# A change to a kernel

A Trainium2 kernel in raw Bass. Each change is traced through the code before it is run; then its result is given, and at the end why.

## The inputs

From the reference program:

~~~python
kernel_name = 'mk_prb_d1_jaxref_r4_a898a2'
~~~

The reference program's inputs, by name, type and shape:

~~~text
L0_attn_x: float32 [2, 1024, 1024]
L0_attn_wq: float32 [1024, 1024]
L0_attn_wk: float32 [1024, 1024]
L0_attn_wv: float32 [1024, 1024]
L0_attn_wo: float32 [1024, 1024]
L0_ffn_W_q: int32 [524288]
L0_ffn_scale: float32 [16384]
L0_ffn_zero: float32 [16384]
~~~

## The kernel

This version passes the check below. Parts that the changes do not touch are left out, as marked.

~~~python
from contextlib import ExitStack
import concourse.bass as bass
from concourse import mybir
F32 = mybir.dt.float32
F16 = mybir.dt.float16
I32 = mybir.dt.int32
ALU = mybir.AluOpType
ACT = mybir.ActivationFunctionType
AX = mybir.AxisListType
RMAX = bass.bass_isa.ReduceOp.max
P = 128
B, S, D = 2, 1024, 1024
H, HD = 32, 32
TOK = B * S
IC = D // P
TT = TOK // P
QT = S // P
PAIRS = B * H
GROUP = 64
NG = D // GROUP
VW = 2 * HD + 1
# ... lines 22 to 29 left out
BLOCKS = [(j, t) for j in KEY_ORDER for t in range(j, QT)]
SLOT = {jt: n for n, jt in enumerate(BLOCKS)}
UNIT = 4
UNITS = len(BLOCKS) // UNIT
CHUNK = 3
CHUNKS = UNITS // CHUNK
CW = CHUNK * UNIT * P
DIAGONALS = [[(0, 8, 2)], [(15, 1, 1), (16, 6, 2)], [(24, 8, 2), (29, 1, 1)]]
SEGMENTS = [(t, 0, 512, False) for t in range(4, QT)] + \
           [(t, 0, (t + 1) * P, True) for t in range(4)] + \
           [(t, 512, (t - 3) * P, True) for t in range(4, QT)]
NSEG = len(SEGMENTS)
# ... lines 42 to 50 left out
def wait(eng, sem, value):
    if isinstance(value, int) and value <= 0:
        return
    eng.wait_ge(sem, value)
def held(eng, value):
    return value if isinstance(value, int) else eng.snap(value)
def build(nc, x, wq, wk, wv, wo, w_packed, w_scale, w_zero, cos_t, sin_t, out):
# ... lines 58 to 61 left out
    o_scr = nc.dram_tensor("o_scr", (B * IC, P, 2, S), F16, kind="Internal").ap()
    x_tiles = x.rearrange("b (t p) d -> (b t) p d", p=P)
    out_tiles = out.rearrange("b (t p) d -> (b t) p d", p=P)
    with ExitStack() as whole:
        def sb(ctx, name, shape, dt):
            return ctx.enter_context(nc.sbuf_tensor(name, shape, dt))
        def sem(name):
            return whole.enter_context(nc.semaphore(name))
        banks = [whole.enter_context(nc.psum_tensor(f"bank{i}", [P, 512], F32)) for i in range(8)]
        ident = sb(whole, "ident", [P, P], F16)
# ... lines 72 to 77 left out
        ffn_scale = sb(whole, "ffn_scale", [P, 1], F32)
        xnT_h = sb(whole, "xnT_h", [P, IC, TOK], F16)
        xnT_l = sb(whole, "xnT_l", [P, IC, TOK], F16)
        def pow2_scales(dve, chain, c0, c1):
            cs = slice(c0, c1)
# ... lines 83 to 89 left out
        with step1:
# ... lines 91 to 134 left out
            with nc.Block("norm_v") as block:
                @block.sync
                def _(sp):
# ... lines 138 to 142 left out
                    wait(sp, s_wh, IC)
                    wait(sp, s_wl, IC)
# ... lines 145 to 153 left out
                def _(pool):
                    pool.memset(ident[:], 0.0).then_inc(s_id, 1)
# ... lines 156 to 158 left out
                    for k in range(2):
                        for h in range(GT):
                            pool.memset(v_st[:, k, :, (h + 1) * VW - 1:(h + 1) * VW], 1.0).then_inc(s_id, 1)
# ... lines 162 to 174 left out
                def _(act):
                    act.wait_ge(s_wup, 1)
                    for c in range(IC):
                        act.activation(wv_h[:, c, :], w_raw[:, c, :], ACT.Copy, scale=w_up[:, 2:3]).then_inc(s_wh, 1)
                    def v_high(t):
                        for n in range(2):
# ... lines 181 to 184 left out
                            act.activation(v_st[:, k, 16 * n:16 * n + 16, r * VW:r * VW + HD],
                                           banks[4 + 2 * (t % 2) + n][:].rearrange("p (h d) -> p h d", d=HD),
                                           ACT.Copy, scale=V_SCALE).then_inc(s_vh, 1)
                    for it in range(NT1):
# ... lines 189 to 191 left out
                        for r in range(GT):
# ... lines 193 to 197 left out
                            act.activation(xnT_h[:, :, t * P:(t + 1) * P],
                                           banks[0 + 2 * (t % 2)][:].bitcast(F16).rearrange("p (c s) -> p c s", s=P),
                                           ACT.Copy).then_inc(s_th, 1)
# ... lines 201 to 204 left out
                def _(dve):
                    done = [0]
                    def chain(ins):
                        done[0] += 1
                        ins.then_inc(s_chain, 1)
# ... lines 210 to 215 left out
                    def split_wv():
# ... lines 217 to 220 left out
                        for c in range(IC):
                            dve.wait_ge(s_wh, c + 1)
                            nc.vector.scalar_tensor_tensor(wv_l[:, c, :], w_raw[:, c, :], w_up[:, 2:3], wv_h[:, c, :],
                                                           ALU.mult, ALU.subtract).then_inc(s_wl, 1)
                    def v_low(t):
                        for n in range(2):
                            dve.wait_ge(s_vh, 2 * t + n + 1)
                            k, r = (t // GT) % 2, t % GT
                            nc.vector.scalar_tensor_tensor(
                                v_st[:, k, 16 * n:16 * n + 16, r * VW + HD:r * VW + 2 * HD],
                                banks[4 + 2 * (t % 2) + n][:].rearrange("p (h d) -> p h d", d=HD), V_SCALE,
                                v_st[:, k, 16 * n:16 * n + 16, r * VW:r * VW + HD],
                                ALU.mult, ALU.subtract).then_inc(s_vl, 1)
# ... lines 234 to 241 left out
                    for it in range(NT1):
                        dve.wait_ge(s_x[it % 2], 16 * (it // 2 + 1))
                        for r in range(GT):
                            for k in range(2):
                                ins = nc.vector.bn_stats(stats[:, r, k, :], xt[:, it % 2, r, 512 * k:512 * k + 512])
                        chain(ins)
                        for r in range(GT):
                            ins = nc.vector.bn_aggr(mv[:, r, :], stats[:, r, :, :].rearrange("p a b -> p (a b)"))
                        chain(ins)
# ... lines 251 to 264 left out
                        for r in range(GT):
# ... lines 266 to 270 left out
                            nc.vector.tensor_tensor(xl[:, t % 2], xt[:, it % 2, r], xh[:, t % 2],
                                                    ALU.subtract).then_inc(s_xl, 1)
                            dve.wait_ge(s_tr, 2 * t + 2)
                            nc.vector.tensor_copy(xnT_l[:, :, t * P:(t + 1) * P],
                                                  banks[1 + 2 * (t % 2)][:].bitcast(F16).rearrange("p (c s) -> p c s", s=P)
# ... lines 276 to 281 left out
                    for w in range(3):
                        ins = nc.vector.tensor_reduce(wmx[:, 13 + w:14 + w], wmx[:, 4 * w:4 * w + 4], AX.X, ALU.max)
                    ins.then_inc(s_bgm, 1)
                    dve.wait_ge(s_all4, 1)
                    for src, dst in ((13, 0), (14, 1), (15, 3)):
                        chain(nc.vector.tensor_copy(w_absmax[:, dst:dst + 1], wmx[:, src:src + 1]))
# ... lines 288 to 295 left out
                def _(pe):
                    pe.wait_ge(s_id, 2)
                    def v_product(t):
                        if t == 0:
                            pe.wait_ge(s_wh, IC)
                            pe.wait_ge(s_wl, IC)
                        pe.wait_ge(s_th, t + 1)
                        pe.wait_ge(s_tl, t + 1)
                        for n in range(2):
                            wait(pe, s_vl, 2 * (t - 2) + n + 1)
                            acc = banks[4 + 2 * (t % 2) + n]
                            cols = slice(512 * n, 512 * n + 512)
                            for c in range(IC):
                                hi, lo = xnT_h[:, c, t * P:(t + 1) * P], xnT_l[:, c, t * P:(t + 1) * P]
                                pe.matmul(acc[:], hi, wv_h[:, c, cols], start=(c == 0), stop=False)
                                pe.matmul(acc[:], hi, wv_l[:, c, cols], start=False, stop=False)
                                ins = pe.matmul(acc[:], lo, wv_h[:, c, cols], start=False, stop=(c == IC - 1))
                            ins.then_inc(s_v, 1)
                    for t in range(TT):
                        for part, ready, read, bank in ((xh, s_xh, s_th, 0), (xl, s_xl, s_tl, 1)):
                            pe.wait_ge(ready, t + 1)
                            wait(pe, read, t - 1)
                            dst = banks[bank + 2 * (t % 2)][:].bitcast(F16)
                            for c in range(IC):
                                ins = pe.transpose(dst[:, c * P:(c + 1) * P], part[:, t % 2, c * P:(c + 1) * P], ident[:])
                            ins.then_inc(s_tr, 1)
# ... lines 322 to 325 left out
        with step2:
            HG = 8
            NGRP = H // HG
            raw = sb(step2, "qk_raw", [P, 2, IC, 256], F32)
            wh = sb(step2, "qk_wh", [P, 2, IC, 2, P], F16)
            wl = sb(step2, "qk_wl", [P, 2, IC, 2, P], F16)
# ... lines 332 to 349 left out
            with nc.Block("qk") as block:
                @block.sync
                def _(sp):
# ... lines 353 to 355 left out
                    def load(g):
                        for w in range(2):
                            if not isinstance(g, int) or g > 0:
# ... lines 359 to 363 left out
                def chunk_out(eng, g, w, tc, part, ab, src):
                    scr = q_scr if w == 0 else k_scr
                    dst = scr[tc // 2, :, part, 16 * ab:16 * ab + 16, 512 * (tc % 2):512 * (tc % 2) + 512]
                    return eng.dma_start(dst[bass.ds(g * HG, HG)].rearrange("h i s -> h i s"), src)
                @block.gpsimd
                def _(pool):
                    def group(g):
                        for w in range(2):
                            for tc in range(TC):
# ... lines 373 to 376 left out
                                if m >= 2 or not isinstance(g, int):
                                    wait(pool, s_rl, 2 * (n - 1))
                                nc.gpsimd.tensor_tensor(rot[:, k, 0], prod[:, k, 0], prod[:, k, 1], ALU.subtract).then_inc(s_rot, 1)
# ... lines 380 to 384 left out
                def _(act):
                    def group(g):
                        first = isinstance(g, int)
                        for w in range(2):
                            wait(act, s_raw[w], 16 * (g + 1))
                            if not first:
                                wait(act, s_ps, (g - 1) * CH + (w + 1) * TC)
                            for ab in range(2):
                                act.activation(wh[:, w, :, ab, :], raw[:, w].rearrange("p c (m a) -> p a c m", a=2)[:, ab],
                                               ACT.Copy, scale=w_up[:, w:w + 1]).then_inc(s_qwh, 1)
                        for w in range(2):
                            for tc in range(TC):
# ... lines 397 to 399 left out
                                for ab in range(2):
                                    wait(act, s_rot, 2 * n + ab + 1)
                                    if ab == 0 and (m >= 2 or not first):
                                        wait(act, s_st[k], 64 * (g * (CH // 2) + m // 2))
                                    act.activation(rh[:, k, ab], rot[:, k, ab], ACT.Copy).then_inc(s_rh, 1)
                                wait(act, s_rl, 2 * (n + 1))
                                wait(act, s_rh, 2 * (n + 1))
                                for part, src in ((0, rh), (1, rl)):
                                    for ab in range(2):
                                        chunk_out(act, g, w, tc, part, ab, src[:, k, ab]).then_inc(s_st[k], 16)
# ... lines 410 to 415 left out
                def _(dve):
                    def group(g):
                        first = isinstance(g, int)
                        if first:
                            dve.wait_ge(s_tab, 32)
                        for w in range(2):
                            for ab in range(2):
                                wait(dve, s_qwh, 4 * g + 2 * w + ab + 1)
                                for c4 in range(2):
                                    cs = slice(4 * c4, 4 * c4 + 4)
                                    ins = nc.vector.scalar_tensor_tensor(
                                        wl[:, w, cs, ab, :], raw[:, w, cs].rearrange("p c (m a) -> p a c m", a=2)[:, ab],
                                        w_up[:, w:w + 1], wh[:, w, cs, ab, :], ALU.mult, ALU.subtract)
                            ins.then_inc(s_qwl, 1)
                        def rotate(m):
# ... lines 431 to 433 left out
                            if m >= 2 or not first:
# ... lines 435 to 437 left out
                            even, odd = banks[2 * k][:], banks[2 * k + 1][:]
# ... lines 439 to 442 left out
                        def low(m):
                            k = m % 2
                            n = g * CH + m
                            for ab in range(2):
                                wait(dve, s_rh, 2 * n + ab + 1)
                                nc.vector.tensor_tensor(rl[:, k, ab], rot[:, k, ab], rh[:, k, ab],
                                                        ALU.subtract).then_inc(s_rl, 1)
                        for m in range(CH):
                            rotate(m)
                            if m >= 1:
                                low(m - 1)
                        low(CH - 1)
# ... lines 455 to 458 left out
                def _(pe):
                    def group(g):
                        first = isinstance(g, int)
                        for w in range(2):
                            wait(pe, s_qwh, 4 * g + 2 * w + 2)
                            wait(pe, s_qwl, 2 * g + w + 1)
                            for tc in range(TC):
# ... lines 466 to 468 left out
                                if m >= 2 or not first:
                                    wait(pe, s_pr, n - 1)
                                for ab in range(2):
                                    acc = banks[2 * k + ab]
                                    for c in range(IC):
                                        hi = xnT_h[:, c, 512 * tc:512 * tc + 512]
                                        lo = xnT_l[:, c, 512 * tc:512 * tc + 512]
                                        pe.matmul(acc[:], wh[:, w, c, ab], hi, start=(c == 0), stop=False)
                                        pe.matmul(acc[:], wh[:, w, c, ab], lo, start=False, stop=False)
                                        ins = pe.matmul(acc[:], wl[:, w, c, ab], hi, start=False, stop=(c == IC - 1))
                                ins.then_inc(s_ps, 1)
# ... lines 480 to 482 left out
        step3_to_5(nc, whole, sb, sem, banks, ident, xnT_h, xnT_l, w_absmax, w_up, w_down, pow2_scales,
                   exp_scale, attn_scale, ffn_scale, q_scr, k_scr, v_scr, y_scr, o_scr, x_tiles, out_tiles,
                   wo, w_packed, w_scale, w_zero)
def step3_to_5(nc, whole, sb, sem, banks, ident, xnT_h, xnT_l, w_absmax, w_up, w_down, pow2_scales,
               exp_scale, attn_scale, ffn_scale, q_scr, k_scr, v_scr, y_scr, o_scr, x_tiles, out_tiles,
               wo, w_packed, w_scale, w_zero):
    wfT_h = sb(whole, "wfT_h", [P, IC, D], F16)
    wfT_l = sb(whole, "wfT_l", [P, IC, D], F16)
    step3 = ExitStack()
    with step3:
# ... lines 493 to 513 left out
        with nc.Block("unpack") as block:
# ... lines 515 to 527 left out
            def _(act):
                act.wait_ge(s_fu, 1)
                for t in range(OT):
                    wait(act, s_ft, 2 * (t - 1))
                    act.activation(wf_h[:, t % 2], wf[:, t], ACT.Copy, scale=w_up[:, 4:5]).then_inc(s_fh, 1)
                    act.wait_ge(s_ft, 2 * t + 1)
                    act.activation(wfT_h[:, :, t * P:(t + 1) * P],
                                   banks[2 * (t % 2)][:].bitcast(F16).rearrange("p (c s) -> p c s", s=P),
                                   ACT.Copy).then_inc(s_fth, 1)
            @block.vector
            def _(dve):
                done = [0]
                def chain(ins):
                    done[0] += 1
                    ins.then_inc(s_fc, 1)
                    dve.wait_ge(s_fc, done[0])
                dve.wait_ge(s_zs, 32)
                for t in range(OT):
# ... lines 546 to 553 left out
                    for a in range(2):
                        ins = nc.vector.tensor_tensor(pairs[:, a], nib[:, k, a].rearrange("p (g m) -> p g m", g=NG), zero,
                                                      ALU.subtract)
                    chain(ins)
# ... lines 558 to 563 left out
                nc.vector.tensor_scalar(ffn_scale[:], w_down[:, 4:5], 1.0 / XN_SCALE, None, ALU.mult).then_inc(s_fu, 1)
                for t in range(OT):
                    dve.wait_ge(s_fh, t + 1)
                    wait(dve, s_ft, 2 * (t - 1))
                    nc.vector.scalar_tensor_tensor(wf_l[:, t % 2], wf[:, t], w_up[:, 4:5], wf_h[:, t % 2],
                                                   ALU.mult, ALU.subtract).then_inc(s_fl, 1)
                    dve.wait_ge(s_ft, 2 * t + 2)
                    nc.vector.tensor_copy(wfT_l[:, :, t * P:(t + 1) * P],
                                          banks[1 + 2 * (t % 2)][:].bitcast(F16).rearrange("p (c s) -> p c s", s=P)
                                          ).then_inc(s_ftl, 1)
            @block.tensor
            def _(pe):
                for t in range(OT):
                    for part, ready, read, bank in ((wf_h, s_fh, s_fth, 0), (wf_l, s_fl, s_ftl, 1)):
                        pe.wait_ge(ready, t + 1)
                        wait(pe, read, t - 1)
                        dst = banks[bank + 2 * (t % 2)][:].bitcast(F16)
                        for c in range(IC):
                            ins = pe.transpose(dst[:, c * P:(c + 1) * P], part[:, t % 2, c * P:(c + 1) * P], ident[:])
                        ins.then_inc(s_ft, 1)
    step4 = ExitStack()
    with step4:
        KR = 3 * HD
        q_st = sb(step4, "q_st", [P, 4, S], F16)
        k_st = sb(step4, "k_st", [P, 4, S], F16)
        v_st = sb(step4, "v_in", [P, 4, 2, 4 * VW], F16)
        p32 = sb(step4, "p32", [P, UNITS * 512], F32)
        p_h = sb(step4, "p_h", [P, 2, UNITS * 512], F16)
        p_l = sb(step4, "p_l", [P, 2, UNITS * 512], F16)
        neg_id = sb(step4, "neg_id", [P, P], mybir.dt.bfloat16)
        past = sb(step4, "past", [P, 2, P], mybir.dt.bfloat16)
        mx = sb(step4, "mx", [P, NSEG], F32)
        nm = sb(step4, "nm", [P, 2, QT], F32)
        m_row = sb(step4, "m_row", [P, 2 * QT], F16)
        mT = sb(step4, "mT", [2 * QT, 2, P], F16)
        c32 = sb(step4, "c32", [P, QT, VW], F32)
        rsum = sb(step4, "rsum", [P, QT], F32)
        osum = sb(step4, "osum", [P, QT, HD], F32)
        o32 = sb(step4, "o32", [P, QT, 4, HD], F32)
        o_h = sb(step4, "o_h", [P, QT * P], F16)
        o_l = sb(step4, "o_l", [P, QT * P], F16)
# ... lines 605 to 611 stand in the diff
        s_a = sem("score_segment_ready")
        s_max = sem("segment_max_ready")
        s_mc = sem("max_small_done")
        s_mr = sem("max_columns_ready")
        s_mt = sem("max_transposed")
        s_mcp = sem("max_rows_ready")
        s_b = sem("scoresT_unit_ready")
        s_exp = sem("probs_unit_ready")
        s_hi = sem("probs_high_ready")
        s_lo = sem("probs_low_dve_ready")
        s_lop = sem("probs_low_pool_ready")
        s_pv = sem("pv_tile_ready")
        s_c = sem("pv_half_copied")
        s_nc = sem("norm_small_done")
        s_norm = sem("head_normalised")
        s_oh = sem("o_high_ready")
        s_ol = sem("o_low_ready")
        s_ot = sem("o_transposed")
        s_oth = sem("oT_high_stored")
        s_otl = sem("oT_low_stored")
        s_ow = sem("oT_written")
        s_f = sem("ffn_half_ready")
        s_fe = sem("ffn_half_added")
        s_xf = [sem(f"x_half_loaded{k}") for k in range(2)]
        s_yw = [sem(f"y_half_written{k}") for k in range(2)]
        GROUPS = PAIRS // 4
        def rounds(eng, body):
            body(0, True, False)
            with eng.Fori(1, GROUPS - 1) as i:
                body(i, False, False)
            body(GROUPS - 1, False, True)
        with nc.Block("attention") as block:
            @block.sync
            def _(sp):
                def load_pair(i, j):
                    g, k = i + j // 4, j % 4
                    n = held(sp, 4 * i + j)
                    if not (isinstance(i, int) and n < 4):
                        wait(sp, s_pv, QT * (n - 3))
                    q_all = q_scr.rearrange("b h r d s -> (b h) (r d) s")[bass.ds(n, 1)].rearrange("a r s -> (a r) s")
                    k_all = k_scr.rearrange("b h r d s -> (b h) (r d) s")[bass.ds(n, 1)].rearrange("a r s -> (a r) s")
                    sp.dma_start(q_st[0:2 * HD, k], q_all).then_inc(s_ld[k], 16)
                    sp.dma_start(q_st[2 * HD:KR, k], q_all[0:HD]).then_inc(s_ld[k], 16)
                    sp.dma_start(k_st[0:HD, k], k_all[0:HD]).then_inc(s_ld[k], 16)
                    sp.dma_start(k_st[HD:KR, k], k_all).then_inc(s_ld[k], 16)
                    v_all = v_scr.rearrange("b h t p c -> (b h) t p c")[bass.ds(n, 1)].rearrange("a t p c -> p (a t) c")
                    sp.dma_start(v_st[:, k], v_all).then_inc(s_ld[k], 16)
                def max_rows(i, j):
                    n = 4 * i + j
                    wait(sp, s_mcp, n + 1)
                    for r in range(2):
                        sp.dma_start(q_st[KR + r:KR + r + 1, j % 4, :].rearrange("a (t s) -> a t s", s=P),
                                     mT[r * QT:(r + 1) * QT, j % 2, :]).then_inc(s_mrow[j % 4], 16)
                def ffn_half(i, hf):
                    cs = slice(512 * hf, 512 * hf + 512)
                    last = i if hf == 0 else held(sp, i - 1)
                    nxt = held(sp, last + 1)
                    store = not (isinstance(last, int) and last < 0)
                    load = not (isinstance(nxt, int) and nxt >= GROUPS)
                    if store:
                        wait(sp, s_fe, 2 * last + hf + 1)
                    for what in (("load", "store") if hf == 0 else ("store", "load")):
                        if what == "store" and store:
                            sp.dma_start(y_scr[bass.ds(last, 1), :, cs].rearrange("a p c -> (a p) c"),
                                         y_st[:, cs]).then_inc(s_yw[hf], 16)
                        if what == "load" and load:
                            sp.dma_start(xf[:, cs], x_tiles[bass.ds(nxt, 1), :, cs].rearrange("a p c -> (a p) c")
                                         ).then_inc(s_xf[hf], 16)
                load_pair(0, 0)
                load_pair(0, 1)
                sp.dma_start(xf[:, 0:512], x_tiles[0, :, 0:512]).then_inc(s_xf[0], 16)
                max_rows(0, 0)
                def body(i, first, last):
                    for j in range(4):
                        if not (last and j >= 2):
                            load_pair(i, j + 2)
                        if j == 0:
# ... lines 689 to 697 stand in the diff
                    g = held(sp, g)
                    count = held(sp, g + 1)
                    wait(sp, s_oth, count)
                    wait(sp, s_otl, count)
                    sp.dma_start(o_scr[bass.ds(g, 1)].rearrange("a p r s -> (a p) r s"), oT_s[:]).then_inc(s_ow, 16)
                rounds(sp, body)
                ffn_half(GROUPS, 1)
                store_group(GROUPS - 1)
                sp.wait_ge(s_ow, 16 * GROUPS)
                for hf in range(2):
                    sp.wait_ge(s_yw[hf], 16 * GROUPS)
            @block.gpsimd
            def _(pool):
                pool.memset(neg_id[:], 0.0).then_inc(s_const, 1)
                pool.memset(past[:], MASKED).then_inc(s_const, 1)
                pool.wait_ge(s_const, 2)
                pool.affine_select(out=neg_id[:], in_=neg_id[:], compare_op=ALU.not_equal, fill=-MASKED,
                                   base=0, pattern=[[-1, P]], channel_multiplier=1).then_inc(s_const, 1)
                for side in range(2):
                    sign = 1 - 2 * side
                    pool.affine_select(out=past[:, side], in_=past[:, side], compare_op=ALU.is_gt, fill=0.0, base=0,
# ... lines 719 to 733 stand in the diff
                    n = 4 * i + j
# ... lines 735 to 764 stand in the diff
                            if u % CHUNK == 0:
# ... lines 766 to 772 stand in the diff
                            if c == 0:
# ... lines 774 to 784 stand in the diff
                            exps(u)
# ... lines 786 to 808 stand in the diff
                    wait(dve, s_max, NSEG * (n + 1))
                    nc.vector.tensor_copy(nm[:, 0, 0:4], mx[:, 4:8])
                    nc.vector.tensor_tensor(nm[:, 0, 4:8], mx[:, 0:4], mx[:, 8:12], ALU.max).then_inc(s_mc, 1)
                    wait(dve, s_mc, 3 * n + 1)
                    nc.vector.tensor_scalar(nm[:, 1], nm[:, 0], -MAX_SCALE, None, ALU.mult).then_inc(s_mc, 1)
                    wait(dve, s_mc, 3 * n + 2)
                    wait(dve, s_mt, n)
                    nc.vector.tensor_copy(m_row[:, 0:QT], nm[:, 1]).then_inc(s_mc, 1)
                    wait(dve, s_mc, 3 * n + 3)
                    nc.vector.tensor_tensor(m_row[:, QT:2 * QT], nm[:, 1], m_row[:, 0:QT], ALU.subtract).then_inc(s_mr, 1)
                def low(i, j, c):
                    n = 4 * i + j
                    cs = slice(c * CW, (c + 1) * CW - POOL_W)
                    wait(dve, s_hi, CHUNKS * n + c + 1)
                    nc.vector.tensor_tensor(p_l[:, j % 2, cs], p32[:, cs], p_h[:, j % 2, cs], ALU.subtract).then_inc(s_lo, 1)
                def normalise(i, j):
                    n = 4 * i + j
                    wait(dve, s_c, 2 * n + 2)
                    nc.vector.reciprocal(rsum[:], c32[:, :, 2 * HD])
                    nc.vector.tensor_tensor(osum[:], c32[:, :, 0:HD], c32[:, :, HD:2 * HD], ALU.add).then_inc(s_nc, 1)
# ... lines 829 to 849 stand in the diff
                max_columns(0, 0)
# ... lines 851 to 883 stand in the diff
                def segment(i, j, s):
                    n, k = 4 * i + j, j % 4
# ... lines 886 to 903 stand in the diff
                                        q_st[0:KR + 2, k, t * P:(t + tiles) * P], start=True, stop=not diagonal)
# ... lines 905 to 941 stand in the diff
                    if j % 2 == 0:
                        wait(pe, s_fe, 2 * i + hf)
# ... lines 944 to 987 stand in the diff
        wo_h = sb(step5, "wo_h", [P, IC, D], F16)
        wo_l = sb(step5, "wo_l", [P, IC, D], F16)
        y_in = sb(step5, "y_in", [P, 2, D], F32)
        y_out = sb(step5, "y_out", [P, 2, D], F32)
        oT = (xnT_h, xnT_l)
        s_wo = [sem(f"wo_loaded{c}") for c in range(4)]
        s_oT = [sem(f"oT_loaded{c}") for c in range(4)]
        s_woh = sem("wo_high_ready")
        s_wol = sem("wo_low_ready")
        s_y = [sem(f"y_loaded{k}") for k in range(2)]
        s_op = sem("out_product_ready")
        s_add = sem("out_added")
        s_out = [sem(f"out_written{k}") for k in range(2)]
        with nc.Block("project") as block:
            @block.sync
            def _(sp):
                view = wo.rearrange("(c p) n -> p c n", p=P)
                for c in range(4):
                    sp.dma_start(wo_raw[:, 2 * c:2 * c + 2, :], view[:, 2 * c:2 * c + 2, :]).then_inc(s_wo[c], 16)
                for c in range(4):
                    for r in range(2):
                        src = o_scr[IC * (c // 2):IC * (c // 2 + 1), :, r, 512 * (c % 2):512 * (c % 2) + 512]
                        sp.dma_start(oT[r][:, :, 512 * c:512 * c + 512], src.rearrange("c p s -> p c s")).then_inc(s_oT[c], 16)
                for k in range(2):
                    sp.dma_start(y_in[:, k], y_scr[k]).then_inc(s_y[k], 16)
                def body(i, last):
                    for k in range(2):
                        t = held(sp, 2 * i + k)
                        ahead = held(sp, t + 2)
                        wait(sp, s_add, 2 * t + 2)
                        sp.dma_start(out_tiles[bass.ds(t, 1)].rearrange("a p d -> (a p) d"), y_out[:, k]).then_inc(s_out[k], 16)
                        if not last:
                            sp.dma_start(y_in[:, k], y_scr[bass.ds(ahead, 1)].rearrange("a p d -> (a p) d")).then_inc(s_y[k], 16)
# ... lines 1021 to 1026 left out
            def _(act):
                for c in range(IC):
                    act.wait_ge(s_wo[c // 2], 16)
                    act.activation(wo_h[:, c, :], wo_raw[:, c, :], ACT.Copy, scale=w_up[:, 3:4]).then_inc(s_woh, 1)
            @block.vector
            def _(dve):
                for c in range(IC):
                    dve.wait_ge(s_woh, c + 1)
                    nc.vector.scalar_tensor_tensor(wo_l[:, c, :], wo_raw[:, c, :], w_up[:, 3:4], wo_h[:, c, :],
                                                   ALU.mult, ALU.subtract).then_inc(s_wol, 1)
                def body(i, first):
                    for k in range(2):
                        t = 2 * i + k
                        for n in range(2):
                            cs = slice(512 * n, 512 * n + 512)
                            wait(dve, s_op, 2 * t + n + 1)
                            if n == 0:
                                wait(dve, s_y[k], 16 * (i + 1))
                                if not first:
                                    wait(dve, s_out[k], 16 * i)
                            nc.vector.scalar_tensor_tensor(y_out[:, k, cs], banks[2 * k + n][:], attn_scale[:],
                                                           y_in[:, k, cs], ALU.mult, ALU.add).then_inc(s_add, 1)
# ... lines 1049 to 1052 left out
            def _(pe):
                pe.wait_ge(s_woh, IC)
                pe.wait_ge(s_wol, IC)
                for c in range(4):
                    pe.wait_ge(s_oT[c], 32)
                def body(i, first):
                    for k in range(2):
                        t = 2 * i + k
                        for n in range(2):
                            if not first:
                                wait(pe, s_add, 2 * (t - 2) + n + 1)
                            acc = banks[2 * k + n]
                            cs = slice(512 * n, 512 * n + 512)
                            at = bass.ds(t * P, P)
                            for c in range(IC):
                                pe.matmul(acc[:], oT[0][:, c, at], wo_h[:, c, cs], start=(c == 0), stop=False)
                                pe.matmul(acc[:], oT[0][:, c, at], wo_l[:, c, cs], start=False, stop=False)
                                ins = pe.matmul(acc[:], oT[1][:, c, at], wo_h[:, c, cs], start=False, stop=(c == IC - 1))
                            ins.then_inc(s_op, 1)
# ... lines 1072 to 1096 left out
~~~

## The check

Each version is built for the chip and then run in the instruction-level simulator with its race detector on. The run must end, and the outputs must be finite and agree with the reference within bounds. A version can fail by a data race, a semaphore race, a deadlock, NaN or inf, wrong values, a read of memory that it has not written, or a refusal by the build. The simulator fills memory that was never written with NaN and refuses most reads of bytes that still belong to an earlier tile.

## Change 1, to the kernel above

~~~diff
--- before.py
+++ after.py
@@ -605,7 +605,10 @@
         oT_s = sb(step4, "oT_s", [P, 2, QT * P], F16)
         xf = sb(step4, "xf", [P, D], F32)
         y_st = sb(step4, "y_st", [P, D], F32)
-        POOL_W = 5 * P
+        POOL_W = 8 * P
+        a_bank = [banks[0], banks[1], banks[5]]
+        b_bank = [banks[2], banks[3], banks[7]]
+        turn_bank, ffn_bank = banks[4], banks[6]
         s_ld = [sem(f"qkv_loaded{k}") for k in range(4)]
         s_const = sem("constants_ready")
         s_mrow = [sem(f"max_rows_loaded{k}") for k in range(4)]
@@ -689,9 +692,8 @@
                             ffn_half(i, 1)
                         if j == 2:
                             ffn_half(i, 0)
-                        if j == 2:
-                            if not first:
-                                store_group(i - 1)
+                        if j == 3 and not first:
+                            store_group(i - 1)
                         if not (last and j == 3):
                             max_rows(i, j + 1)
                 def store_group(g):
@@ -719,15 +721,23 @@
                                        pattern=[[sign, P]], channel_multiplier=-sign).then_inc(s_const, 1)
                 pool.wait_ge(s_const, 5)
                 pool.memset(k_st[KR:KR + 2, :, :], 1.0 / MAX_SCALE).then_inc(s_const, 1)
+                def group_low(i):
+                    wait(pool, s_oh, i)
+                    wait(pool, s_ot, 2 * (i - 1))
+                    nc.gpsimd.tensor_tensor(o_l[:], o32[:].rearrange("p t h d -> p (t h d)"), o_h[:],
+                                            ALU.subtract).then_inc(s_ol, 1)
                 def body(i, first, last):
                     for j in range(4):
                         n = 4 * i + j
+                        if j == 1 and not first:
+                            group_low(i)
                         for c in range(CHUNKS):
                             cs = slice((c + 1) * CW - POOL_W, (c + 1) * CW)
                             wait(pool, s_hi, CHUNKS * n + c + 1)
                             nc.gpsimd.tensor_tensor(p_l[:, j % 2, cs], p32[:, cs], p_h[:, j % 2, cs],
                                                     ALU.subtract).then_inc(s_lop, 1)
                 rounds(pool, body)
+                group_low(GROUPS)
             @block.scalar
             def _(act):
                 def copy_rows(i, j):
@@ -735,30 +745,29 @@
                     wait(act, s_mt, n + 1)
                     if not (isinstance(i, int) and n < 2):
                         wait(act, s_mrow[(j - 2) % 4], 32 * (i + (j - 2) // 4 + 1))
-                    act.activation(mT[:, j % 2, :], banks[7][0:2 * QT].bitcast(F16)[:, 0:P], ACT.Copy).then_inc(s_mcp, 1)
+                    act.activation(mT[:, j % 2, :], turn_bank[0:2 * QT].bitcast(F16)[:, 0:P], ACT.Copy).then_inc(s_mcp, 1)
                 def copy_pv(i, j, half):
                     n = 4 * i + j
                     wait(act, s_pv, QT * n + 4 * (half + 1))
                     if half == 0:
                         wait(act, s_norm, n)
                     act.activation(c32[:, 4 * half:4 * half + 4, :].rearrange("p t c -> p (t c)"),
-                                   banks[4 + half][:, 0:4 * VW], ACT.Copy).then_inc(s_c, 1)
-                def group_high(i, j):
-                    g = i - 1
+                                   turn_bank[:, 0:4 * VW], ACT.Copy).then_inc(s_c, 1)
+                def group_high(i):
                     wait(act, s_norm, 4 * i)
-                    wait(act, s_ot, 2 * g)
+                    wait(act, s_ot, 2 * (i - 1))
                     act.activation(o_h[:], o32[:].rearrange("p t h d -> p (t h d)"), ACT.Copy).then_inc(s_oh, 1)
-                def group_high_out(i):
-                    g = i - 1
-                    wait(act, s_ot, 2 * g + 1)
-                    wait(act, s_ow, 16 * g)
-                    act.activation(oT_s[:, 0], banks[7][:].bitcast(F16), ACT.Copy).then_inc(s_oth, 1)
+                def group_out(i, part):
+                    wait(act, s_ot, 2 * (i - 1) + part + 1)
+                    if part == 0:
+                        wait(act, s_ow, 16 * (i - 1))
+                    act.activation(oT_s[:, part], turn_bank[:].bitcast(F16), ACT.Copy).then_inc((s_oth, s_otl)[part], 1)
                 copy_rows(0, 0)
                 def body(i, first, last):
                     for j in range(4):
                         n = 4 * i + j
                         if j == 1 and not first:
-                            group_high(i, j)
+                            group_high(i)
                         def exps(u):
                             c = u // CHUNK
                             wait(act, s_b, UNITS * n + u + 1)
@@ -766,7 +775,7 @@
                                 wait(act, s_hi, CHUNKS * (n - 1) + c + 1)
                                 wait(act, s_lo, CHUNKS * (n - 1) + c + 1)
                                 wait(act, s_lop, CHUNKS * (n - 1) + c + 1)
-                            act.activation(p32[:, 512 * u:512 * u + 512], banks[2 + (u + j) % 2][:], ACT.Exp,
+                            act.activation(p32[:, 512 * u:512 * u + 512], b_bank[u % 3][:], ACT.Exp,
                                            scale=exp_scale[:]).then_inc(s_exp, 1)
                         def high(c):
                             wait(act, s_exp, UNITS * n + CHUNK * (c + 1))
@@ -774,11 +783,12 @@
                                 wait(act, s_pv, QT * (n - 1))
                             act.activation(p_h[:, j % 2, c * CW:(c + 1) * CW], p32[:, c * CW:(c + 1) * CW],
                                            ACT.Copy).then_inc(s_hi, 1)
-                        for u in range(3):
-                            exps(u)
+                        exps(0)
+                        exps(1)
+                        if j in (2, 3) and not first:
+                            group_out(i, j - 2)
+                        exps(2)
                         high(0)
-                        if j == 1 and not first:
-                            group_high_out(i)
                         if not (first and j == 0):
                             copy_pv(i, j - 1, 0)
                         for u in range(3, 6):
@@ -786,23 +796,25 @@
                         high(1)
                         if not (first and j == 0):
                             copy_pv(i, j - 1, 1)
-                        for u in range(6, 9):
-                            exps(u)
-                        high(2)
+                        exps(6)
+                        exps(7)
                         if not (last and j == 3):
                             copy_rows(i, j + 1)
+                        exps(8)
+                        high(2)
                 rounds(act, body)
                 copy_pv(GROUPS - 1, 3, 0)
                 copy_pv(GROUPS - 1, 3, 1)
-                group_high(GROUPS, 1)
-                group_high_out(GROUPS)
+                group_high(GROUPS)
+                group_out(GROUPS, 0)
+                group_out(GROUPS, 1)
             @block.vector
             def _(dve):
                 def seg_max(i, j, s):
                     n = 4 * i + j
                     t, k0, w, diagonal = SEGMENTS[s]
                     wait(dve, s_a, NSEG * n + s + 1)
-                    src = banks[s % 2][:, 0:w]
+                    src = a_bank[s % 3][:, 0:w]
                     nc.vector.tensor_reduce(mx[:, s:s + 1], src, AX.X, ALU.max).then_inc(s_max, 1)
                 def max_columns(i, j):
                     n = 4 * i + j
@@ -829,21 +841,12 @@
                     wait(dve, s_nc, n + 1)
                     nc.vector.tensor_tensor(o32[:, :, j % 4, :], osum[:], rsum[:].unsqueeze(2).to_broadcast([P, QT, HD]),
                                             ALU.mult).then_inc(s_norm, 1)
-                def group_low(i):
-                    wait(dve, s_oh, i)
-                    nc.vector.tensor_tensor(o_l[:], o32[:].rearrange("p t h d -> p (t h d)"), o_h[:],
-                                            ALU.subtract).then_inc(s_ol, 1)
-                def group_low_out(i):
-                    g = i - 1
-                    wait(dve, s_ot, 2 * i)
-                    wait(dve, s_ow, 16 * g)
-                    nc.vector.tensor_copy(oT_s[:, 1], banks[7][:].bitcast(F16)).then_inc(s_otl, 1)
                 def ffn_add(i, hf):
                     cs = slice(512 * hf, 512 * hf + 512)
                     wait(dve, s_f, 2 * i + hf + 1)
                     wait(dve, s_xf[hf], 16 * (i + 1))
                     wait(dve, s_yw[hf], 16 * i)
-                    nc.vector.scalar_tensor_tensor(y_st[:, cs], banks[6][:], ffn_scale[:], xf[:, cs],
+                    nc.vector.scalar_tensor_tensor(y_st[:, cs], ffn_bank[:], ffn_scale[:], xf[:, cs],
                                                    ALU.mult, ALU.add).then_inc(s_fe, 1)
                 for s in range(NSEG):
                     seg_max(0, 0, s)
@@ -851,33 +854,25 @@
                 def body(i, first, last):
                     for j in range(4):
                         ahead = not (last and j == 3)
-                        if j == 1 and not first:
-                            group_low(i)
+                        if not (first and j == 0):
+                            low(i, j - 1, 2)
                         if j in (0, 2) and not (first and j == 0):
                             ffn_add(i - 1 if j == 0 else i, 1 if j == 0 else 0)
-                        for s in range(0, 4):
-                            if ahead:
+                        if ahead:
+                            for s in range(0, 6):
                                 seg_max(i, j + 1, s)
                         low(i, j, 0)
-                        if j == 1 and not first:
-                            group_low_out(i)
-                        for s in range(4, 8):
-                            if ahead:
+                        if ahead:
+                            for s in range(6, NSEG):
                                 seg_max(i, j + 1, s)
-                        low(i, j, 1)
-                        for s in range(8, NSEG):
-                            if ahead:
-                                seg_max(i, j + 1, s)
-                        if ahead:
                             max_columns(i, j + 1)
                         if not (first and j == 0):
                             normalise(i, j - 1)
-                        low(i, j, 2)
+                        low(i, j, 1)
                 rounds(dve, body)
+                low(GROUPS - 1, 3, 2)
                 ffn_add(GROUPS - 1, 1)
                 normalise(GROUPS - 1, 3)
-                group_low(GROUPS)
-                group_low_out(GROUPS)
             @block.tensor
             def _(pe):
                 pe.wait_ge(s_const, 6)
@@ -886,18 +881,18 @@
                     t, k0, w, diagonal = SEGMENTS[s]
                     if s == 0:
                         wait(pe, s_ld[k], 80 * (i + j // 4 + 1))
-                    wait(pe, s_max, NSEG * n + s - 1)
-                    ins = pe.matmul(banks[s % 2][:, 0:w], q_st[0:KR, k, t * P:(t + 1) * P], k_st[0:KR, k, k0:k0 + w],
+                    wait(pe, s_max, NSEG * n + s - 2)
+                    ins = pe.matmul(a_bank[s % 3][:, 0:w], q_st[0:KR, k, t * P:(t + 1) * P], k_st[0:KR, k, k0:k0 + w],
                                     start=True, stop=not diagonal)
                     if diagonal:
-                        ins = pe.matmul(banks[s % 2][:, w - P:w], neg_id[:], past[:, 0], start=False, stop=True)
+                        ins = pe.matmul(a_bank[s % 3][:, w - P:w], neg_id[:], past[:, 0], start=False, stop=True)
                     ins.then_inc(s_a, 1)
                 def unit(i, j, u):
                     n, k = 4 * i + j, j % 4
                     if u == 0:
                         wait(pe, s_mrow[k], 32 * (i + 1))
-                    wait(pe, s_exp, UNITS * n + u - 1)
-                    acc = banks[2 + (u + j) % 2]
+                    wait(pe, s_exp, UNITS * n + u - 2)
+                    acc = b_bank[u % 3]
                     for col, kt, t, tiles in unit_runs(u):
                         diagonal = t == kt
                         ins = pe.matmul(acc[:, col:col + tiles * P], k_st[0:KR + 2, k, kt * P:(kt + 1) * P],
@@ -905,37 +900,38 @@
                         if diagonal:
                             ins = pe.matmul(acc[:, col:col + P], neg_id[:], past[:, 1], start=False, stop=True)
                     ins.then_inc(s_b, 1)
-                def pv(i, j, t):
+                def pv(i, j, t, group_before=None):
                     n, k = 4 * i + j, j % 4
+                    if t in (0, 3):
+                        chunks = CHUNKS * n + (2 if t == 0 else 3)
+                        wait(pe, s_hi, chunks)
+                        wait(pe, s_lo, chunks)
+                        wait(pe, s_lop, chunks)
                     if t == 0:
-                        wait(pe, s_hi, CHUNKS * (n + 1))
-                        wait(pe, s_lo, CHUNKS * (n + 1))
-                        wait(pe, s_lop, CHUNKS * (n + 1))
-                    if t % 4 == 0:
-                        wait(pe, s_c, 2 * (n - 1) + t // 4 + 1)
-                    acc = banks[4 + t // 4][:, (t % 4) * VW:(t % 4 + 1) * VW]
+                        if group_before is None:
+                            wait(pe, s_mcp, n + 3 if not (isinstance(n, int) and n == PAIRS - 1) else PAIRS)
+                        else:
+                            wait(pe, (s_oth, s_otl)[group_before], i)
+                    if t == 4:
+                        wait(pe, s_c, 2 * n + 1)
+                    acc = turn_bank[:, (t % 4) * VW:(t % 4 + 1) * VW]
                     for kt in range(t + 1):
                         at = SLOT[(kt, t)] * P
                         v = v_st[:, k, kt // 4, (kt % 4) * VW:(kt % 4 + 1) * VW]
                         pe.matmul(acc, p_h[:, j % 2, at:at + P], v, start=(kt == 0), stop=False)
                         ins = pe.matmul(acc, p_l[:, j % 2, at:at + P], v, start=False, stop=(kt == t))
                     ins.then_inc(s_pv, 1)
-                def transpose_max(i, j, after_group):
+                def transpose_max(i, j):
                     n = 4 * i + j
                     wait(pe, s_mr, n + 1)
-                    wait(pe, s_mcp, n)
-                    if after_group:
-                        wait(pe, s_otl, i)
-                    pe.transpose(banks[7][0:2 * QT].bitcast(F16)[:, 0:P], m_row[:], ident[:]).then_inc(s_mt, 1)
-                def transpose_group(i, part):
+                    wait(pe, s_c, 2 * (n - 1))
+                    pe.transpose(turn_bank[0:2 * QT].bitcast(F16)[:, 0:P], m_row[:], ident[:]).then_inc(s_mt, 1)
+                def transpose_group(i, part, turn_sem, turn):
                     src = (o_h, o_l)[part]
                     wait(pe, (s_oh, s_ol)[part], i)
-                    if part == 0:
-                        wait(pe, s_mcp, 4 * i + 2 if not (isinstance(i, int) and i == GROUPS) else PAIRS)
-                    else:
-                        wait(pe, s_oth, i)
+                    wait(pe, turn_sem, turn)
                     for t in range(QT):
-                        ins = pe.transpose(banks[7][:].bitcast(F16)[:, t * P:(t + 1) * P], src[:, t * P:(t + 1) * P], ident[:])
+                        ins = pe.transpose(turn_bank[:].bitcast(F16)[:, t * P:(t + 1) * P], src[:, t * P:(t + 1) * P], ident[:])
                     ins.then_inc(s_ot, 1)
                 def ffn(i, j):
                     hf = j // 2
@@ -944,44 +940,43 @@
                     for c in range(4 * (j % 2), 4 * (j % 2) + 4):
                         at = bass.ds(i * P, P)
                         cs = slice(512 * hf, 512 * hf + 512)
-                        pe.matmul(banks[6][:], xnT_h[:, c, at], wfT_h[:, c, cs], start=(c == 0), stop=False)
-                        pe.matmul(banks[6][:], xnT_h[:, c, at], wfT_l[:, c, cs], start=False, stop=False)
-                        ins = pe.matmul(banks[6][:], xnT_l[:, c, at], wfT_h[:, c, cs], start=False, stop=(c == IC - 1))
+                        pe.matmul(ffn_bank[:], xnT_h[:, c, at], wfT_h[:, c, cs], start=(c == 0), stop=False)
+                        pe.matmul(ffn_bank[:], xnT_h[:, c, at], wfT_l[:, c, cs], start=False, stop=False)
+                        ins = pe.matmul(ffn_bank[:], xnT_l[:, c, at], wfT_h[:, c, cs], start=False, stop=(c == IC - 1))
                         yield
                     if j % 2 == 1:
                         ins.then_inc(s_f, 1)
                     yield
                 for s in range(NSEG):
                     segment(0, 0, s)
-                transpose_max(0, 0, False)
+                transpose_max(0, 0)
                 def body(i, first, last):
                     for j in range(4):
+                        n = 4 * i + j
                         ahead = not (last and j == 3)
                         behind = not (first and j == 0)
+                        before = j - 2 if j in (2, 3) and not first else None
                         filler = ffn(i, j)
-                        if j == 1 and not first:
-                            transpose_group(i, 0)
                         for u in range(UNITS):
                             unit(i, j, u)
-                            if ahead:
-                                segment(i, j + 1, u)
-                            if behind and u < QT:
-                                pv(i, j - 1, u)
-                            if u in (1, 3, 5, 7):
+                            if ahead and u < 6:
+                                segment(i, j + 1, 2 * u)
+                                segment(i, j + 1, 2 * u + 1)
+                            if u % 2 == 1:
                                 next(filler)
-                            if u == 4 and j == 1 and not first:
-                                transpose_group(i, 1)
-                        if ahead:
-                            for s in range(UNITS, NSEG):
-                                segment(i, j + 1, s)
+                            if behind:
+                                for t in {2: (0, 1, 2, 3), 4: (4, 5), 5: (6, 7)}.get(u, ()):
+                                    pv(i, j - 1, t, before)
+                            if u == 7 and ahead:
+                                transpose_max(i, j + 1)
                         next(filler)
-                        if ahead:
-                            transpose_max(i, j + 1, j == 1 and not first)
+                        if j in (1, 2) and not first:
+                            transpose_group(i, j - 1, s_mcp, n + 2)
                 rounds(pe, body)
                 for t in range(QT):
                     pv(GROUPS - 1, 3, t)
-                transpose_group(GROUPS, 0)
-                transpose_group(GROUPS, 1)
+                transpose_group(GROUPS, 0, s_c, 2 * PAIRS)
+                transpose_group(GROUPS, 1, s_oth, GROUPS)
     step5 = ExitStack()
     with step5:
         wo_raw = sb(step5, "wo_raw", [P, IC, D], F32)
~~~

### Trace

1. The hunks in order.
- Tile setup: POOL_W goes from 5*P to 8*P. Names are given to banks: a_bank = 0, 1, 5; b_bank = 2, 3, 7; turn_bank = 4; ffn_bank = 6.
- sync: `store_group(i - 1)` moves from j == 2 to j == 3.
- gpsimd: new `group_low` writes o_l and increments s_ol; the width of its p_l share follows POOL_W.
- scalar: mT, c32 and both halves of oT_s are now read from turn_bank; `group_out` increments s_oth or s_otl; exps read b_bank[u % 3]; copy_rows moves before exps(8).
- vector: seg_max reads a_bank[s % 3]; group_low and group_low_out go; low(…, 2) is deferred to the next round.
- tensor: three-deep waits on s_max and s_exp; pv, transpose_max and transpose_group share turn_bank with new waits on s_mcp, s_c, s_oth and s_otl; the round is reordered.

2. Score banks. NSEG is 4 + 4 + 4 = 12 and UNITS is 36/4 = 9, both divisible by 3, so rotations stay aligned across pairs. Segment s of pair n overwrites what s - 3 left, and `wait(pe, s_max, NSEG * n + s - 2)` counts exactly maxima up to s - 3. For s = 0, n = 1 it asks for 10, which covers segment 9, bank 9 % 3 = 0. Units: `UNITS * n + u - 2` at u = 0, n = 1 asks for 7, covering unit 6 in bank 0. Both close on those waits.

3. Low parts. CW = 3*4*128 = 1536. DVE takes [1536c, 1536c + 512) and Pool takes [1536c + 512, 1536c + 1536): disjoint and complete. Deferred `low(i, j - 1, 2)` reads p32 chunk 2, and exps(6) of the next pair waits s_lo for that count. DVE reaches that low at the start of its round, before anything that needs exps(6). It closes.

4. Does pv with t = 0..2 read p_h from a chunk not yet ready, since it waits for two chunks only? KEY_ORDER is left out, but DIAGONALS puts block starts at 0, 8, 15, 16, 22, 24, 29, 32, whose run lengths are 8, 7, 1, 6, 2, 5, 3, 4. With run length 8 - j these are keys 0, 1, 7, 2, 6, 3, 5, 4. Keys 0, 1, 2 lie below slot 22, within chunks 0 and 1 (slots 0 to 23); key 3 starts at 24, and t = 3 waits for the third chunk. Sound.

5. Round 0 on turn_bank (i = 0, j = 0). The prologue issues transpose_max(0, 0): s_mt = 1. ACT runs `copy_rows(0, 0)`: s_mcp = 1. PE then runs unit 0, held by `wait(pe, s_mrow[k], 32 * (i + 1))`, which sync raises only after s_mcp reaches 1. There is no pv since `behind` is false. At u = 7 PE issues transpose_max(0, 1), needing s_mr 2 and s_c 0. The overwrite of the bank is ordered after the ACT read through s_mrow. DVE gives s_mr 2 after segments 0 to 11 of pair 1, which PE has issued by u = 5, and low(0, 0, 0), which needs s_hi 1 from high(0). s_mt becomes 2. ACT has done exps(6) and exps(7) and runs copy_rows(0, 1): s_mcp = 2. Unit 8 needs s_exp 6, already there. Round 0 ends with s_mcp = 2.

6. Round 1 (i = 0, j = 1). PE issues units 0, 1, 2 and segments 0 to 5 of pair 2. At u = 2 the dictionary gives (0, 1, 2, 3), so `pv(i, j - 1, t, before)` is pv(0, 0, 0, None), since before is None while first. Inside it n = 4*0 + 0 = 0. The waits s_hi, s_lo, s_lop ≥ 2 are met from round 0. Then comes `wait(pe, s_mcp, n + 3 if not (isinstance(n, int) and n == PAIRS - 1) else PAIRS)`, that is s_mcp ≥ 3.

7. Can s_mcp reach 3 there? Its only increment is copy_rows, `.then_inc(s_mcp, 1)`. The third is copy_rows(0, 2), in ACT's round 1 after exps(7), and it starts with `wait(act, s_mt, n + 1)` with n = 2, so s_mt ≥ 3. The third s_mt increment is transpose_max(0, 2), which PE issues at u = 7 of round 1, behind the blocked pv at u = 2. PE's waits are taken in its stream, so that transpose cannot be reached. Does ACT get there anyway? After high(0) of round 1 it stops at `copy_pv(i, j - 1, 0)`, which waits s_pv ≥ 4, and s_pv is 0. The cycle closes twice over.

8. Is the pv index possibly the current round's pair, which would alter the count? The call passes j - 1, so n is one below the round's pair N. The transposes issued before the pv cover pairs 0 to N, giving s_mcp at most N + 1 = n + 2. transpose_group, called after transpose_max with the round's own n, uses `n + 2` = N + 2, which is reachable. The arm for the last pair also shows it: n = 62, reached in the last group's j = 3 round, takes the group_before path, while the tail asks for PAIRS = 64, the total. So the count n + 3 is one too high on every path with group_before None except the tail.

9. Could anything fail before this point? The attention block through round 0 has been walked: ffn_bank 6 is written by PE for ffn(0, 0) and no other engine touches it yet, and bank 7 no longer carries transposes. Pool's group_low is not called while first; its operands o32, o_h, o_l are SBUF, so the rule in the Trainium skill's PSUM page that GpSimd cannot touch PSUM is kept. ACT's new reads of turn_bank are of PSUM, which the same page allows. SBUF allocations do not change.

10. Remaining places, briefly. group_out(i, 1) writes oT_s[:, 1] after s_ot 2i; part 0 took the s_ow wait earlier on the same engine, and store_group at j == 3 waits both semaphores. transpose_max overwrites turn_bank after `wait(pe, s_c, 2 * (n - 1))`, which at N + 1 asks for 2N: both halves of pair N - 1 copied. These appear consistent but are never reached past round 1.

11. Weighing. The s_mcp wait in pv is unsatisfiable on every schedule, at the second round of the first group, with PE, ACT, DVE (waiting for further segments) and sync all stopped behind it. Nothing met earlier shows a race or a refusal. The forecast is a deadlock.

Verdict before the run: it deadlocks (chance of passing: 2 in 100).

### Result

The version deadlocked.

~~~text
DeadlockException: Deadlock detected!
simulate(): machine quiescent with 47 timeline(s) still parked — deadlock:
  core 0 I-3863: parked on SemWait { wait: SyncWait { sync_type: semaphore, id: 173, ant_name: Some("max_rows_ready"), wait_mode: sem_ge_imm, wait_value: Some(3), wait_reg: None }, receive_overhead_ns: 0 }
  core 0 I-4084: parked on SemWait { wait: SyncWait { sync_type: semaphore, id: 176, ant_name: Some("probs_high_ready"), wait_mode: sem_ge_imm, wait_value: Some(5), wait_reg: None }, receive_overhead_ns: 35 }
  core 0 I-4249: parked on SemWait { wait: SyncWait { sync_type: semaphore, id: 179, ant_name: Some("pv_tile_ready"), wait_mode: sem_ge_imm, wait_value: Some(4), wait_reg: None }, receive_overhead_ns: 8 }
[cut]
~~~

## Trying a fix

Step 7 found it: "max_rows_ready" is s_mcp, parked at 3 under pv's `n + 3`, while "pv_tile_ready" at 4 is ACT's copy_pv. The repair must count pairs 0 to n + 1, hence `n + 2`. Moving group_low to Pool also dropped DVE's order before normalise overwrites o32; s_ol restores it.

~~~diff
--- before.py
+++ after.py
@@ -840,4 +840,6 @@
                     nc.vector.tensor_tensor(osum[:], c32[:, :, 0:HD], c32[:, :, HD:2 * HD], ALU.add).then_inc(s_nc, 1)
                     wait(dve, s_nc, n + 1)
+                    if j == 0:
+                        wait(dve, s_ol, i)
                     nc.vector.tensor_tensor(o32[:, :, j % 4, :], osum[:], rsum[:].unsqueeze(2).to_broadcast([P, QT, HD]),
                                             ALU.mult).then_inc(s_norm, 1)
@@ -910,5 +912,5 @@
                     if t == 0:
                         if group_before is None:
-                            wait(pe, s_mcp, n + 3 if not (isinstance(n, int) and n == PAIRS - 1) else PAIRS)
+                            wait(pe, s_mcp, n + 2 if not (isinstance(n, int) and n == PAIRS - 1) else PAIRS)
                         else:
                             wait(pe, (s_oth, s_otl)[group_before], i)
~~~

The transpose for pair n + 1 was issued one round earlier, so s_mcp reaches n + 2 without this pv, and that count still protects turn_bank. The s_ol wait holds DVE in round j = 1 until Pool has read o32; Pool needs only s_oh i and the previous group's s_ot, both reached earlier, so no cycle forms. The main risk is an order in the later groups that the first deadlock hid; the traced turns of the bank close. Chance of passing: 88 in 100.

The patched version passed the check.

The run confirms that the patched version ends in the simulator with no race reported; it was not run on a chip. The patch cures the deadlock and keeps the change, giving up only the overlap of Pool's group_low with DVE's overwrite of o32. Neither hunk was tested alone. "parked at 3 under pv's `n + 3`" is not certain: sync's max_rows(0, 2) runs `wait(sp, s_mcp, n + 1)`, also 3, and the instruction order suggests it. The line for pv's own wait would then be in the part of the message that is cut.

## Why change 1 failed

The rule that decides it comes from the code: a wait must count only increments that need nothing later in its own engine's stream. Before the change, pv wrote banks 4 and 5 and the transposes bank 7, so pv needed no s_mcp count. A chip would hang too: the Trainium skill's page on debugging hangs names unsatisfiable semaphore waits as a cause. The o32 order came from DVE's own waits between group_low and normalise's overwrite, such as `wait(dve, s_nc, n + 1)`, which counts a DVE instruction later than group_low.

The trace in hindsight. The forecast was right, by the real cause. Steps 6 and 7 decided it, and step 8 generalised it correctly. Step 4 rebuilt the left-out KEY_ORDER from DIAGONALS; the patched version's pass fits that but does not test it alone. The closings in step 10 were not exercised by the failing run; the patched version ran through them and passed.

One omission: the steps check only that Pool's group_low has legal operands. They do not order its read of o32 against the DVE write in normalise(i, 0). In the failing version nothing printed orders that pair, and the run stopped before it. The hunk `wait(dve, s_ol, i)` orders it; being one more wait, it cannot be what lifts the deadlock. No run showed that race, since the count and this wait were patched together.

To carry over. When several uses are moved onto one PSUM bank with counted semaphores, count on each path, the first trip included, how many increments the waiting engine's own earlier instructions can lead to, and compare that with the awaited value. When work moves to another engine, look also for the orders that the waits in its old engine's stream gave.
